# A change to a kernel

A Trainium2 kernel in Tile. Each change is traced through the code before it is run; then its result is given, and at the end why.

## The kernel

This version passes the check below. Parts that the changes do not touch are left out, as marked.

~~~python
from contextlib import ExitStack
import concourse.bass as bass
import concourse.tile as tile
from concourse import mybir
from concourse._compat import with_exitstack
from concourse.masks import make_identity
F32 = mybir.dt.float32
F32R = mybir.dt.float32r
F16 = mybir.dt.float16
BF = mybir.dt.bfloat16
I32 = mybir.dt.int32
AF = mybir.ActivationFunctionType
# ... lines 13 to 17 left out
P = 128
NEG_SLOPE = 0.2
EPS = 1e-16
LN_EPS = 1e-5
BIG = float(2**100)
NOWHERE = 1 << 13
GRP = 8
def _index(ap):
    return bass.IndirectOffsetOnAxis(ap=ap, axis=0)
SL = 17
CAP = SL * P
SLF = 14
FRONT = 256
BACK = CAP + P + 256
WINDOW = ((0,), (0,), (0,), (0, 1), (0, 1), (1,), (1,), (1, 2), (1, 2), (1, 2), (2,), (2, 3), (2, 3), (2, 3),
# ... lines 33 to 38 stand in the diff
    tc: tile.TileContext,
    x: bass.AP,
    src: bass.AP,
    dst: bass.AP,
    etype: bass.AP,
    layers,
    out: bass.AP,
):
    nc = tc.nc
    N, D = x.shape
    R = layers[0]["W"].shape[0]
    E = src.shape[0]
    NB = (N + P - 1) // P
    NP = NB * P
# ... lines 53 to 55 left out
    H1 = l1["H"]
    F1 = D // H1
    EP = 125
    ET = E // EP
    assert EP * ET == E and D % P == 0 and H1 == 4 and l2["H"] == 1 and R == 3
    RW = D + 4
    HW = RW // 2
    CW = F1 + 1
    LL = FRONT + E + BACK
    NK = (NB - 1) * SL + SLF
    V, S, G, T = nc.vector, nc.scalar, nc.gpsimd, nc.tensor
    OOB = float(1 << 20)
    dram = ctx.enter_context(tc.tile_pool(name="fdram", bufs=1, space=DRAM))
    keep = ctx.enter_context(tc.tile_pool(name="keep", bufs=1))
    first_rows = {0: 0, 1: 1, 2: 2}
    ed_d = dram.tile([4, LL], F32, name="ed_d")
# ... lines 72 to 74 left out
    kt1 = dram.tile([NP * R, 4], F32, name="kt1")
    xb_d = dram.tile([NP + P, D], F32, name="xb_d")
    q1_d = dram.tile([NP + P, H1 * R * 3], BF, name="q1_d")
    w2_d = dram.tile([R * DT * P, 2 * D], F32, name="w2_d")
    ident = keep.tile([P, P], F32, name="fident")
    make_identity(nc, ident)
    row = keep.tile([P, P], F32, name="frow")
    G.iota(row, pattern=[[1, P]], base=0, channel_multiplier=0, allow_small_or_imprecise_dtypes=True)
    col = keep.tile([P, 1], F32, name="fcol")
    G.iota(col, pattern=[[0, 1]], base=0, channel_multiplier=1, allow_small_or_imprecise_dtypes=True)
# ... lines 85 to 100 left out
    dl = keep.tile([P, NB, SL + 1], F32, name="fdl")
    rel = keep.tile([P, NB, SL], F32, name="rel")
    pall = keep.tile([P, NB, SL, H1], F32, name="pall")
# ... lines 104 to 113 left out
    class Buffers:
        def __init__(self):
# ... lines 116 to 118 left out
            self.at = {}
        def __getitem__(self, key):
            t = share[self.at[key]]
            return t if key[0] == "row" else t[:, :D]
        def want(self, *key):
            self.waiting.insert(0, key)
            self.go()
        def free(self, *key):
            self.spare.append(self.at.pop(key))
            self.go()
        def go(self):
            while self.waiting and self.spare:
                key = self.waiting.pop(0)
                self.at[key] = self.spare.pop(0)
                kind, i = key
                if kind == "W":
                    nc.sync.dma_start(self[key], l1["W"].rearrange("r (t p) f -> (r t) p f", p=P)[i])
                elif kind == "x":
                    n = min(P, N - i * P)
                    nc.sync.dma_start(self[key][:n], x[i * P:i * P + n, :])
    def prepare(work, bank, wide, half):
# ... lines 140 to 158 left out
        V.tensor_scalar(dB, di, BIG, None, op0=ALU.mult)
        store(ed_d[1], dB)
        for a, lo_, n in ((front, 0, FRONT), (pad, FRONT + E, BACK)):
            G.dma_start(ed_d[:, lo_:lo_ + n].rearrange("r (p k) -> p r k", p=P), a)
# ... lines 163 to 166 left out
        V.scalar_tensor_tensor(rx, si, float(R), ti, op0=ALU.mult, op1=ALU.add)
        store(ed_d[0], rx)
        yield
        win = wide[:EP, :ET + P]
        c = ed_d[1:2, FRONT:FRONT + 1]
# ... lines 172 to 175 left out
        store(ed_d[2], tf)
# ... lines 177 to 196 left out
        store(ed_d[3], df)
# ... lines 198 to 200 left out
        T.matmul(pc[:1, :2], ones, cnt, start=True, stop=True)
        V.tensor_copy(bad, pc[:1, :2])
        yield
    def transposes(psum, blocks):
        pts = []
        for i in range(DT // 2):
            pt = psum.tile([P, 2, 2 * P], F32, name=f"pt{i}", bufs=2)
            for f in range(2):
                for c, a in enumerate(blocks):
                    T.transpose(pt[:, f, c * P:(c + 1) * P], a[:, (2 * i + f) * P:(2 * i + f + 1) * P], ident)
            pts.append(pt)
        return pts
    def split_parts(work, pts, w, name="t"):
        parts = []
        for i, pt in enumerate(pts):
            H, L = (work.tile([P, 2, w if name != "t" else 2 * P], F32R, name=f"{name}{s}{i}",
                              bufs=2 if name == "t" else 1) for s in "HL")
            S.copy(H[:, :, :w], pt[:, :, :w])
            V.tensor_sub(L[:, :, :w], pt[:, :, :w], H[:, :, :w].bitcast(F32))
            parts.append((H, L))
        return parts
    def times(to, a, parts):
        w = to.shape[-1]
        n = 0
        for i, hl in enumerate(parts):
            for t in hl:
                for f in range(2):
                    T.matmul(to, a[:, 2 * i + f, :], t[:, f, :w], start=(n == 0), stop=(n == 2 * DT - 1))
                    n += 1
    def weights_kq(buf, work, psum, bank, kqr, wk, kqs, wH, wL, nodes, more):
# ... lines 231 to 236 left out
        def turn(m):
            raw = [buf["W", 2 * m + c] for c in range(2)]
            pts = transposes(psum, raw)
            for c in range(2):
                i = 2 * m + c
                S.copy(wH[:, i, :D], raw[c])
# ... lines 243 to 245 left out
        def product(m, parts):
# ... lines 247 to 250 left out
            S.copy(sm[:16], pk[:16, :2 * P])
            return r, t, sm
        def place(r, t, sm):
            pb = bank[:, 2 * P:]
            for c in range(2):
                T.transpose(pb[:, c * 16:(c + 1) * 16], sm[:16, c * P:(c + 1) * P], ident[:16, :16])
# ... lines 257 to 265 left out
        for m in range(M + 2):
            if m < M:
                got[m] = turn(m)
# ... lines 269 to 274 left out
    def nodes_kq(buf, pre, work, psum, bank, wk, kqs, wH, wL, qq, more, edges_ready):
# ... lines 276 to 278 left out
        def turn(m):
# ... lines 280 to 286 left out
        def product(m, parts):
# ... lines 288 to 291 left out
            S.copy(sm[:48, :w], pk[:48])
            return sm
        def place(m, sm):
# ... lines 295 to 298 left out
            for c in range(nb):
                T.transpose(pb[:, c * 48:(c + 1) * 48], sm[:48, c * P:(c + 1) * P], ident[:48, :48])
            g = work.tile([P, 2, 48], F32, name="g48", bufs=2)
            S.copy(g[:, :nb], pb[:, :48 * nb].rearrange("p (c k) -> p c k", c=nb))
            kk = pre.tile([P, 2, R, H1], F32, name="kk", bufs=2)
# ... lines 304 to 306 left out
            (G if m < NCH - 4 else nc.sync).dma_start(
                kt1[b * P * R:(b + nb) * P * R, :].rearrange("(c p r) h -> p c r h", c=nb, r=R), kk[:, :nb])
# ... lines 309 to 311 left out
        def first(i):
            g, i = divmod(i, 3)
            r, c = divmod(g, 2)
            if i == 0 and c == 0:
                buf.want("row", r)
# ... lines 317 to 319 left out
            for t in (2 * i, 2 * i + 1):
                for n, (a, w) in enumerate(((tH, wH), (tH, wL), (tL, wH))):
                    T.matmul(po[g][:, :HALF], a[:, t % 2, :], w[:, r * DT + t, c * HALF:(c + 1) * HALF],
# ... lines 323 to 325 left out
            o = buf["row", r]
            if c == 0:
                G.memset(o.rearrange("p (h f) -> p h f", h=H1)[:, :, F1:CW], 1.0)
            S.copy(o.rearrange("p (h f) -> p h f", h=H1)[:, 2 * c:2 * c + 2, :F1],
                   po.pop(g)[:, :HALF].rearrange("p (h f) -> p h f", h=2))
            if c == 1:
                nc.scalar.dma_start(tab1[:P * R, :].rearrange("(p r) f -> p r f", r=R)[:, r, :], o)
                buf.free("row", r)
# ... lines 334 to 340 left out
        def begin(m):
            if m in (-5, 0):
                got[len(got)] = turn(len(got))
            fill(early.get(m, 0))
# ... lines 345 to 347 left out
        for m in range(1, NCH + 2):
            if m >= NCH:
                place(m - 2, prod.pop(m - 2))
            elif m > 1:
                got[m] = turn(m)
# ... lines 353 to 360 left out
    def base(b):
        return SLF + (b - 1) * SL if b else 0
    def slots(b):
        return SL if b else SLF
    def slot(k):
        return divmod(k - SLF + SL, SL) if k >= SLF else (0, k)
    def rounds(b):
        return [[j for j in r if j < slots(b)] for r in ROUNDS]
    regs = {}
    def gather_rows(to, tab, b, j):
        i = ridx[:, b]
        if b in first_rows:
            i = rfirst[:, first_rows[b]]
        return G.indirect_dma_start(out=to, out_offset=None, in_=tab, in_offset=_index(i[:, j:j + 1]),
                                    bounds_check=NP * R - 1, oob_is_err=False)
    def start(b, into):
        if b == 0:
            return 0
        if b not in into:
            into[b] = nc.sync.value_load(starts[0:1, 0, b:b + 1], min_val=0, max_val=E)
        return into[b]
# ... lines 382 to 385 left out
    def at(t, rw, off, ap, s):
        c = t[rw:rw + 1, bass.ds(s + (FRONT + off), 1)]
        return bass.AP(tensor=c.tensor, offset=c.offset, ap=ap)
    a_st = {}
    xs = {}
    def a_load(pre, b):
        s = a_st[b] = {}
        r0 = start(b, regs)
        s["T"] = pre.tile([3 * (SL + 1), P], F32, name="T", bufs=2)
        nc.sync.dma_start(s["T"], at(ed_d, 0, 0, [[LL, 3], [P, SL + 1], [1, P]], r0))
    def a_load2(work, b):
        s = a_st[b]
        r0 = start(b, regs)
        s["sT"] = work.tile([P, CAP], BF, name="sT", bufs=2)
        nc.sync.dma_start(s["sT"], at(dr_d, 0, 0, [[0, P], [1, CAP]], r0))
        s["q"] = work.tile([P, H1 * R * 3], BF, name="q1", bufs=2)
        nc.sync.dma_start(s["q"], nodes(b, q1_d))
    def x_load(pre, b, to=None):
        n = min(P, N - b * P)
        xs[b] = pre.tile([P, D], F32, name="xr", bufs=1) if to is None else to[:, :D]
# ... lines 406 to 417 left out
    def phase1(pre, work, psum, wH, wL, qq):
        kts = [work.tile([P, SL, H1], F32, name=f"kt{i}", bufs=1) for i in range(3)]
        als = [work.tile([P, SL + 2, H1], F32, name=f"al{i}", bufs=1) for i in range(2)]
        for t in als + kts:
            V.memset(t, 0.0)
        rows = share[:3]
        for t in rows:
            V.memset(t.rearrange("p (h f) -> p h f", h=H1)[:, :, F1:CW], 1.0)
        st = a_st
        gathered = {}
        behind = mybir.DependencyInfo(mybir.DependencyClass.Sync, mybir.DependencyReason.DATA)
        def a_window(b):
            s = st[b]
            s["f"] = work.tile([H1 * SL, 3 * P + 1], F32, name="w", bufs=2)
            nc.sync.dma_start(s["f"], at(ed_d, 3, -P - 1, [[P, SL], [0, H1], [1, 3 * P + 1]], start(b, regs)))
        def a_index(b):
# ... lines 434 to 436 left out
            T.transpose(pT[:, :n], s["T"], ident[:n, :n])
        def a_index2(b):
            pT = st[b]["pi"]
            c = SL + 1
            V.tensor_scalar(dl[:, b, :], pT[:, c:2 * c], 1.0 / BIG, n_all[:, b:b + 1], op0=ALU.mult,
                            op1=ALU.subtract)
            inv = work.tile([P, SL], F32, name="inv", bufs=2)
            V.tensor_scalar(inv, dl[:, b, :SL], float(P), OOB, op0=ALU.is_ge, op1=ALU.mult)
# ... lines 445 to 451 left out
        def a_next(b):
            s = st[b]
            pT = s["pi"]
            T.matmul(pT[:, 64:65], ident[0:1, 0:1].to_broadcast([1, P]), dl[0:1, b, slots(b):slots(b) + 1],
# ... lines 456 to 462 left out
            V.tensor_scalar(junk, dl[:, b, :SL], own, 0.0, op0=ALU.is_lt, op1=ALU.add, accum_out=s["cnt"])
        def a_next2(b):
            s = st[b]
            pT = s["pi"]
            T.matmul(pT[:, 66:67], rel3[:, 1, 0:1].to_broadcast([P, P]), s["cnt"], start=True, stop=True)
# ... lines 468 to 482 left out
        def a_gather(b, j):
            gathered[b, j] = gather_rows(kts[b % 3][:, j, :], kt1, b, j).ins
        def a_q(b):
            s = st[b]
            V.tensor_scalar(s["sT"], s["sT"], cols[:, b:b + 1], None, op0=ALU.is_equal)
# ... lines 488 to 491 left out
        def a_q2(b):
            s = st[b]
            pq = psum.tile([P, 2, 512], F32, name="pq", bufs=1)
            nq = H1 * R * 3
            hs = (SL + 1) // 2
            for j in range(SL):
                T.matmul(pq[:, j // hs, (j % hs) * nq:(j % hs + 1) * nq], s["sT"][:, j * P:(j + 1) * P],
                         s["q"], start=True, stop=True)
            s["pq"] = pq
        def a_q3(b):
            s = st[b]
            pq = s["pq"]
            nq = H1 * R * 3
            hs = (SL + 1) // 2
            tq = work.tile([P, SL, H1, R * 3], F32, name="tq", bufs=1)
            for c in range(2):
                n = min(hs, SL - c * hs)
# ... lines 509 to 515 stand in the diff
            a = work.tile([P, SL, H1], F32, name="a", bufs=2)
            V.tensor_add(a, s["qe"], kts[b % 3])
            s["al"] = als[b % 2]
            V.scalar_tensor_tensor(s["al"][:, 1:SL + 1, :], a, NEG_SLOPE, a, op0=ALU.mult, op1=ALU.max)
        def a_max(b):
            s = st[b]
            pa = psum.tile([P, 512], F32, name="pa", bufs=1)
            for c in range(3):
                T.transpose(pa[:H1 * SL, c * P:(c + 1) * P],
                            s["al"].rearrange("p j h -> p (j h)")[:, c * H1:(c + SL) * H1], ident)
            s["pa"] = pa
        def a_scan(b):
            s = st[b]
            pa, f = s["pa"], s["f"]
            F, B = (share[i][:H1 * SL, b % 2 * HW:b % 2 * HW + n] for i, n in ((7, 3 * P), (8, 2 * P)))
            V.tensor_tensor_scan(F, f[:, 0:3 * P], pa[:H1 * SL, :3 * P], -3e38, op0=ALU.add, op1=ALU.max)
            V.tensor_tensor_scan(B[:, ::-1], f[:, P + 1:3 * P + 1][:, ::-1], F[:, P:3 * P][:, ::-1], -3e38,
                                 op0=ALU.add, op1=ALU.max)
            s["e"] = work.tile([H1 * SL, P], F32, name="e", bufs=2)
            V.tensor_sub(s["e"], pa[:H1 * SL, P:2 * P], B[:, :P])
            S.activation(s["e"], s["e"], AF.Exp)
        def a_back(b):
            s = st[b]
            T.transpose(s["pa"][:, 3 * P:3 * P + H1 * SL], s["e"], ident[:H1 * SL, :H1 * SL])
        def a_put(b):
            V.tensor_copy(pall[:, b].rearrange("p j h -> p (j h)"), st.pop(b)["pa"][:, 3 * P:3 * P + H1 * SL])
# ... lines 542 to 545 left out
        def d_turn(b):
            xr = xs.pop(b)
            xt[b] = work.tile([P, 2, DT, P], F32R, **spare.get(b, dict(name="xT", bufs=2)))
            pt = psum.tile([P, 2, 512], F32, name="px", bufs=1)
            for t in range(DT):
                T.transpose(pt[:, t // 3, (t % 3) * P:(t % 3 + 1) * P], xr[:, t * P:(t + 1) * P], ident)
            p3 = pt[:, :, :3 * P]
            st["x", b] = xr, p3
        def d_split(b):
            xr, p3 = st.pop(("x", b))
            xT = xt[b].rearrange("p s (c t) n -> p s c (t n)", c=2)
            S.copy(xT[:, 0], p3)
            V.tensor_sub(xT[:, 1], p3, xT[:, 0].bitcast(F32))
            xb = share[4][:, :D]
            V.tensor_add(xb, xr, b2r)
            nc.sync.dma_start(xb_d[b * P:(b + 1) * P, :], xb)
        def d_group(n, b, r, c):
            g, k = divmod(n, 6)
            po = psum.tile([P, 512], F32, name="po", bufs=2)
            xT = xt[b]
            n = 0
            for t in range(DT):
                i = r * DT + t
                sl = slice(c * HALF, (c + 1) * HALF)
# ... lines 570 to 577 stand in the diff
        def d_row(b, r, c):
            po = st.pop(("po", b, r, c))
            if c == 0:
                n_rows.append(b)
            o = rows[len(n_rows) % 3]
            to = o.rearrange("p (h f) -> p h f", h=H1)[:, 2 * c:2 * c + 2, :F1]
            S.copy(to, po[:, :HALF].rearrange("p (h f) -> p h f", h=2))
            if c == 1:
                nc.sync.dma_start(
                    tab1[b * P * R:(b + 1) * P * R, :].rearrange("(p r) f -> p r f", r=R)[:, r, :], o)
                if b == 1:
# ... lines 589 to 598 left out
        def w_split(i):
            w = w2.pop(i)
            hl = work.tile([P, 2, D], F32R, name="w2hl", bufs=1)
            S.copy(hl[:, 0, :], w)
            V.tensor_sub(hl[:, 1, :], w, hl[:, 0, :].bitcast(F32))
            for s in range(2):
                j = work.tile([P, D], BF, name="w2j", bufs=1)
                V.scalar_tensor_tensor(j, w, 1.0, kq2[:, s, :], op0=ALU.mult, op1=ALU.mult,
# ... lines 607 to 615 left out
        q1s = work.tile([P, NB, H1 * R, 3], BF, name="q1s", bufs=1)
        split3([q1s[:, :, :, i] for i in range(3)], qq.rearrange("p b h r -> p b (h r)"), work, [P, NB, H1 * R])
        nc.sync.dma_start(q1_d[:NP, :].rearrange("(b p) k -> p b k", p=P), q1s.rearrange("p b k s -> p b (k s)"))
        nc.sync.dma_start(q1_d[NP:, :], als[0].rearrange("p j h -> p (j h)")[:, :H1 * R * 3 // 2].bitcast(BF))
        d_turn(1)
        d_split(1)
        x_load(pre, 2)
        for b in range(2):
            a_load2(work, b)
        def a_gathers(b):
            for j in range(slots(b)):
                a_gather(b, j)
        def a_loads(b):
            a_load(pre, b)
        def a_loads2(b):
            a_load2(work, b)
# ... lines 632 to 651 stand in the diff
                ev.setdefault(6 * b + d, []).append((f, NB - 1 if f is x_next and b == GB else b + o))
        for n in range(max(ev) + 1):
            for f, b in ev.get(n, ()):
                f(b)
            b, i = divmod(n, 6)
            if n == 2:
                nc.sync.dma_start(share[3][:, :D], x[:P, :])
            if n == 8:
                V.tensor_add(share[4][:, :D], share[3][:, :D], b2r)
                nc.sync.dma_start(xb_d[:P, :], share[4][:, :D])
            m = n - 6 * (GB - 1)
# ... lines 663 to 676 left out
            if n < len(groups):
                d_group(n, *groups[n])
            if 0 < n <= len(groups):
                d_row(*groups[n - 1])
    def phase2(work, psum, wH, wL):
        bias1 = work.tile([P, D], F32, name="fbias1", bufs=1)
        nc.sync.dma_start(bias1, l1["b"][None, :].to_broadcast([P, D]))
        last_w2 = second_weights(R - 1, wH, wL)
        gs = share + [work.tile([P, RW], F32, name=f"g{i}", bufs=1) for i in range(5)]
        NG = len(gs)
        rows = [work.tile([P, RW], F32, name=f"r2_{i}", bufs=1) for i in range(3)]
        for t in rows:
            V.memset(t[:, D + 2:D + 3], 1.0)
            V.memset(t[:, D + 3:], 0.0)
# ... lines 691 to 696 stand in the diff
        def gather(k):
            gather_rows(gs[k % NG], tab1, *in_turn(k))
# ... lines 699 to 707 stand in the diff
            b, j = in_turn(k)
            n = [i for i, r in enumerate(rounds(b)) if r[-1] == j]
            batch = [x for x in (BATCHES if b else [[m] for m in range(len(ROUNDS))]) if n and n[0] == x[-1]]
            if not batch:
                return
            if batch[0][0] == 0:
                blk[b] = {"acc": psum.tile([P, 2, 512], F32, name="acc", bufs=2)}
            acc = blk[b]["acc"]
            o = [(i, t) for r in rounds(b) for i in r for t in WINDOW[i]]
            for m, h in ((m, h) for m in batch[0] for h in range(H1)):
                c = slice(h % 2 * CW, (h % 2 + 1) * CW)
                for i, t in o:
                    if i not in rounds(b)[m]:
                        continue
                    u = [x for x, y in o if y == t]
                    sel, g = st[b, i]
                    T.matmul(acc[32 * t:32 * t + 32, h // 2, c], sel[:, h, 32 * (t - WINDOW[i][0]):][:, :32],
                             g[:, h * CW:(h + 1) * CW], start=(i == u[0] and h % 2 == 0), stop=(i == u[-1]),
                             skip_group_check=True)
        def e_y(b):
# ... lines 728 to 733 left out
            for h in range(H1):
                f = slice(h * F1, (h + 1) * F1)
                V.scalar_tensor_tensor(y[:, f], acc[:, h // 2, h % 2, :F1], rz[:, h // 2, h % 2:h % 2 + 1],
                                       bias1[:, f], op0=ALU.mult, op1=ALU.add)
        def e_x(b):
            s = blk[b]
            s["ey"] = work.tile([P, D], F32, name="ey", bufs=1)
            S.activation(s["ey"], s["y"], AF.Exp)
        def e_first(b):
# ... lines 743 to 748 left out
            ey = s["ey"] = work.tile([P, D], F32, name="ey", bufs=1)
            for h in range(H1):
                f = slice(h * F1, (h + 1) * F1)
                V.scalar_tensor_tensor(y[:, f], acc[:, h // 2, h % 2, :F1], rz[:, h // 2, h % 2:h % 2 + 1],
                                       bias1[:, f], op0=ALU.mult, op1=ALU.add)
                if h % 2:
                    f = slice(h // 2 * HALF, (h // 2 + 1) * HALF)
                    S.activation(ey[:, f], y[:, f], AF.Exp)
            for c in range(2):
                f = slice(c * HALF, (c + 1) * HALF)
                V.tensor_scalar(ey[:, f], ey[:, f], 1.0, -1.0, op0=ALU.min, op1=ALU.add)
                V.scalar_tensor_tensor(ey[:, f], y[:, f], 0.0, ey[:, f], op0=ALU.max, op1=ALU.add)
        def e_h(b):
            s = blk[b]
            V.tensor_scalar(s["ey"], s["ey"], 1.0, -1.0, op0=ALU.min, op1=ALU.add)
            V.scalar_tensor_tensor(s["ey"], s["y"], 0.0, s["ey"], op0=ALU.max, op1=ALU.add)
        def e_t(b):
            s = blk[b]
            pt = psum.tile([P, 2, 512], F32, name="pt", bufs=1)
            s["hT"] = work.tile([P, 2, DT, P], F32R, name="hT", bufs=2)
            for t in range(DT):
                T.transpose(pt[:, t // 3, (t % 3) * P:(t % 3 + 1) * P], s["ey"][:, t * P:(t + 1) * P], ident)
            s["pt"] = pt
        def e_s(b):
            s = blk[b]
            p3 = s["pt"][:, :, :3 * P]
            hT = s["hT"].rearrange("p s (c t) n -> p s c (t n)", c=2)
            S.copy(hT[:, 0], p3)
        def e_s2(b):
            s = blk[b]
            p3 = s["pt"][:, :, :3 * P]
            hT = s["hT"].rearrange("p s (c t) n -> p s c (t n)", c=2)
            V.tensor_sub(hT[:, 1], p3, hT[:, 0].bitcast(F32))
        def d_part(b, r, c, i):
# ... lines 783 to 788 left out
            for t in (2 * i, 2 * i + 1):
                for n, (k, w) in enumerate(((0, wH), (0, wL), (1, wH))):
                    T.matmul(po[:, :wd], hT[:, k, t, :], w[:, r * DT + t, sl], start=(t == 0 and n == 0),
                             stop=(t == DT - 1 and n == 2))
        def d_row(b, r, c):
# ... lines 794 to 797 left out
            S.copy(o[:, c * HW:c * HW + wd], po[:, :wd])
# ... lines 799 to 806 left out
        ev = {}
        def when(k, f, *a):
            ev.setdefault(k, []).append((f, a))
        LAG = 5
        first = SLF + LAG - 1
        for d, f in ((3, e_t), (3, e_s), (3, e_s2)):
            when(first + d, f, order[0])
        for i, b in enumerate(order):
            e = SLF + i * SL + LAG
            if i > 0:
                for d, f in ((0, e_y), (1, e_x), (2, e_h), (3, e_t), (4, e_s), (4, e_s2)):
                    when(e + d, f, b)
            e += 6
            for m in range(6 * R):
                rc = divmod(m // 3, 2)
                k = e + m * SL // (6 * R) if i else first + 5 + m * (SL + 3) // (6 * R)
                when(k, d_part, b, *rc, m % 3)
# ... lines 824 to 832 stand in the diff
                sums(k - LAG)
            if k == first:
                e_first(order[0])
            if 0 <= k - LAG + 2 < NK:
                high(k - LAG + 2)
            for f, a in ev.get(k, []):
                f(*a)
            if k == NK + LAG:
                for b in range(len(xbs)):
                    x_load3(b)
    def x_load3(b):
        nc.sync.dma_start(xbs[b % len(xbs)], nodes(b, xb_d))
    def phase3(work, psum):
        for i in range(2):
            xbs.append(work.tile([P, D], F32, name=f"xb3_{i}", bufs=1))
# ... lines 848 to 860 left out
        V.tensor_copy(row_p, row)
        def gather(k):
            b, j = slot(k)
            gather_rows(gs[:, k % NG, :], tab2, b, j)
        def a_load(b):
            s = blk[b] = {}
            r0 = start(b, regs)
            s["f"] = work.tile([SL, 3 * P + 1], F32, name="f", bufs=2)
            nc.sync.dma_start(s["f"], at(ed_d, 3, -P - 1, [[P, SL], [1, 3 * P + 1]], r0))
            s["d"] = work.tile([1, CAP], BF, name="d", bufs=2)
            nc.sync.dma_start(s["d"], at(dr_d, 0, 0, [[CAP, 1], [1, CAP]], r0))
        def a_spread(b, i):
            s = blk[b]
            if i == 0:
                s["sT"] = work.tile([P, CAP], BF, name="sT", bufs=1)
            n = min(4, SL - 4 * i) * P
            bc = psum.tile([P, 512], F32, name="bc", bufs=1)
            T.matmul(bc[:, :n], one, s["d"][:, 4 * i * P:4 * i * P + n], start=True, stop=True)
# ... lines 879 to 882 left out
            V.tensor_scalar(s["sT"][:, 4 * i * P:4 * i * P + n], bc[:, :n], cols[:, b:b + 1], None, op0=ALU.is_equal)
# ... lines 884 to 889 left out
        def a_q2(b):
# ... lines 891 to 893 left out
            for j in range(SL):
                T.matmul(pq[:, j * nq:(j + 1) * nq], s["sT"][:, j * P:(j + 1) * P],
                         q2s[:, b].rearrange("p r s -> p (r s)"), start=True, stop=True)
        def a_q3(b):
# ... lines 898 to 900 left out
            s["qe"] = work.tile([P, SL], F32, name="qe", bufs=2)
            V.tensor_reduce(s["qe"], oh, AX.X, ALU.add)
        def a_alpha(b):
# ... lines 904 to 906 left out
            while i < slots(b):
                c = (base(b) + i) % NG
                n = min(slots(b) - i, NG - c)
                V.tensor_add(a[:, i:i + n], s["qe"][:, i:i + n], gs[:, c:c + n, HALF])
                i += n
            if i < SL:
                V.tensor_copy(a[:, i:], s["qe"][:, i:])
            al = als[b % 2]
            V.scalar_tensor_tensor(al[:, 1:SL + 1], a, NEG_SLOPE, a, op0=ALU.mult, op1=ALU.max)
        def a_turn(b):
            pa = blk[b]["pa"] = psum.tile([P, 512], F32, name="pa", bufs=1)
            for c in range(3):
                T.transpose(pa[:SL, c * P:(c + 1) * P], als[b % 2][:, c:c + SL], ident)
        def a_scan(b):
            s = blk[b]
            pa, f = s["pa"], s["f"]
            F = work.tile([SL, 3 * P], F32, name="F", bufs=1)
            V.tensor_tensor_scan(F, f[:, 0:3 * P], pa[:SL, :3 * P], -3e38, op0=ALU.add, op1=ALU.max)
            B = work.tile([SL, 2 * P], F32, name="B", bufs=1)
            V.tensor_tensor_scan(B[:, ::-1], f[:, P + 1:3 * P + 1][:, ::-1], F[:, P:3 * P][:, ::-1], -3e38,
                                 op0=ALU.add, op1=ALU.max)
            s["e"] = work.tile([SL, P], F32, name="e", bufs=2)
            V.tensor_sub(s["e"], pa[:SL, P:2 * P], B[:, :P])
        def a_exp(b):
            e = blk[b]["e"]
            S.activation(e, e, AF.Exp)
        def a_back(b):
            s = blk[b]
            T.transpose(s["pa"][:, 3 * P:3 * P + SL], s["e"], ident[:SL, :SL])
        def a_put(b):
            s = blk[b]
            s["p"] = work.tile([P, SL], F32, name="p2", bufs=3)
            V.tensor_copy(s["p"], s["pa"][:, 3 * P:3 * P + SL])
        def high(b, n):
            for j in rounds(b)[n]:
                p = blk[b]["p"][:, j:j + 1]
                lo, hi = WINDOW[j][0] * 32, WINDOW[j][-1] * 32 + 32
                sel = work.tile([P, hi - lo], F32, name=f"selp{hi - lo}", bufs=9 if hi - lo == 32 else 8)
                V.tensor_scalar(sel, row_p[:, lo:hi], dl[:, b, j:j + 1], p, op0=ALU.is_equal, op1=ALU.mult)
                st[b, j] = sel
        def sums(b, n):
# ... lines 948 to 951 left out
            for c in range(2):
                for j, t in o:
                    if j not in rounds(b)[n]:
                        continue
                    u = [x for x, y in o if y == t]
                    T.matmul(acc[32 * t:32 * t + 32, c, :HW], st[b, j][:, 32 * (t - WINDOW[j][0]):][:, :32],
                             gs[:, (base(b) + j) % NG, c * HW:(c + 1) * HW], start=(j == u[0]), stop=(j == u[-1]))
        def windows():
# ... lines 960 to 966 left out
            d = dl[:, :, :SL]
# ... lines 968 to 975 left out
        def windows2(out_):
            po = psum.tile([P, 512], F32, name="bc", bufs=1)
            T.matmul(po[:1, :1], out_, rel3[:, 1, 0:1], start=True, stop=True)
            V.tensor_add(bad[:, 0:1], bad[:, 0:1], po[:1, :1])
            V.tensor_add(flag, bad[:, 0:1], bad[:, 1:2])
        def e_y(b):
# ... lines 982 to 988 left out
            V.scalar_tensor_tensor(yc, acc[:, :, :HALF], rz, yc, op0=ALU.mult, op1=ALU.add)
# ... lines 990 to 999 left out
        def e_sd(b):
            sd = blk[b]["sd"]
            S.activation(sd, sd, AF.Sqrt)
        spare = work.tile([1, 1], F32, name="spare", bufs=1)
        V.memset(spare, 1.0)
        def e_ready():
            S.activation(spare, spare, AF.Exp)
        def e_low(b):
# ... lines 1008 to 1011 left out
            V.scalar_tensor_tensor(s["low"], s["mv"][:, 0:1], -1.0, sd, op0=ALU.mult, op1=ALU.mult)
        def e_out(b):
            s = blk[b]
            y = s["y"]
            S.activation(y, y, AF.Identity, bias=s["low"], scale=s["sd"])
# ... lines 1017 to 1019 left out
            elif b == 0:
# ... lines 1021 to 1024 left out
            if b > 0:
                tc.add_manual_dep(i.ins, stored[-1].name, whole_dep, reason="the next group's rows go over this one's")
            stored.append(i.ins)
        ev = {}
        def when(k, f, *a):
            ev.setdefault(k, []).append((f, a))
        LAG = SL + 10
        for b in range(NB):
            when(max(base(b) - 12, 0), a_load, b)
            q = base(b) - 4 if b > 1 else 2 + 12 * b
            for i in range(5):
                when(q + 2 * i, a_spread, b, i)
                when(q + 1 + 2 * i, a_spread2, b, i)
            for d, f in ((10, a_q), (11, a_q2), (12, a_q3)):
                when(q + d, f, b)
            e = base(b) + slots(b)
            for d, f in ((2, a_alpha), (3, a_turn), (4, a_scan), (5, a_exp), (6, a_back), (7, a_put)):
                when(e + d, f, b)
            s = base(b) + LAG + max(slots(b) - SL, -1)
            for n in range(len(ROUNDS)):
                when(s + n - 2, high, b, n)
                when(s + n if b != NB - 2 else NK + (4 if n < 2 else 7), sums, b, n)
            s += len(ROUNDS)
            if b + len(xbs) < NB:
                when(s + 30, x_load3, b + len(xbs))
            if b == NB - 2:
                s = NK + 14
            for d, f in ((0, e_y), (1, e_n), (4, e_sd), (5, e_low), (7, e_out)):
                when(s + d, f, b)
        when(base(NB - 1) + SL, e_ready)
        for k in range(max(ev) + 1):
            if k < NK:
                gather(k)
            for f, a in ev.get(k, []):
# ... lines 1059 to 1063 left out
    with tc.manual_schedule():
        with tc.tile_pool(name="share", bufs=1) as pool:
            share = [pool.tile([P, RW], F32, name=f"share{i}") for i in range(9)]
            two = pall.rearrange("p b j h -> p (b j h)")
            xbs = [t[:, :D] for t in share] + [two[:, i * D:(i + 1) * D] for i in range(2)]
            with tc.tile_pool(name="wbuf", bufs=1) as wbuf:
                wH = wbuf.tile([P, R * DT, D + 2], F32R, name="wH")
                wL = wbuf.tile([P, R * DT, D + 2], F32R, name="wL")
                with tc.tile_pool(name="pre", bufs=1) as pre:
                    qq = pre.tile([P, NB, H1, R], F32, name="qq")
                    with tc.tile_pool(name="work0", bufs=1) as work, tc.tile_pool(
                        name="psum0", bufs=1, space=PSUM
                    ) as psum:
# ... lines 1077 to 1083 left out
                        kqr = work.tile([P, DT, 2, H1], F32, name="kqr", bufs=1)
# ... lines 1085 to 1094 left out
                    with tc.tile_pool(name="work1", bufs=1) as work, tc.tile_pool(
                        name="psum1", bufs=1, space=PSUM
                    ) as psum:
# ... lines 1098 to 1113 left out
):
    nc = tc.nc
    N, D = x.shape
    R = layers[0]["W"].shape[0]
    E = src.shape[0]
    NB = (N + P - 1) // P
    NP = NB * P
    DT = D // P
    HALF = D // 2
    EP = 125
    ET = E // EP
    assert EP * ET == E and D % P == 0
    NS = (E + NB * P) // P + 1
# ... lines 1127 to 1129 left out
    dram = ctx.enter_context(tc.tile_pool(name="dram", bufs=1, space=DRAM))
    const = ctx.enter_context(tc.tile_pool(name="const", bufs=1))
    wpool = ctx.enter_context(tc.tile_pool(name="wpool", bufs=1))
    ident = const.tile([P, P], F32, name="ident")
    make_identity(nc, ident)
    ident16 = const.tile([P, P], BF, name="ident16")
    nc.vector.tensor_copy(ident16, ident)
    row = const.tile([P, P], F32, name="row")
    nc.gpsimd.iota(row, pattern=[[1, P]], base=0, channel_multiplier=0,
                   allow_small_or_imprecise_dtypes=True)
    col = const.tile([P, 1], F32, name="col")
    nc.gpsimd.iota(col, pattern=[[0, 1]], base=0, channel_multiplier=1,
                   allow_small_or_imprecise_dtypes=True)
    rec = const.tile([P, NS, 4], I32, name="rec")
    dl = const.tile([P, NS], F32, name="dl")
# ... lines 1145 to 1148 left out
    def load_weights(ly):
        H = ly["H"]
# ... lines 1151 to 1161 left out
    def attention_weights(ly, w, kq, work, psum):
        H = ly["H"]
        for r in range(R):
            for t in range(DT):
                wT = work.tile([P, DT, P], F32, name="wT")
                for g in range(2):
                    pt = psum.tile([P, 512], F32, name="pt")
                    for j in range(3):
                        nc.tensor.transpose(pt[:, j * P:(j + 1) * P], w[:, t, r, g, j * P:(j + 1) * P], ident)
                    nc.scalar.copy(wT[:, 3 * g:3 * g + 3, :].rearrange("p a b -> p (a b)"), pt[:, :3 * P])
# ... lines 1172 to 1176 left out
    def table_rows(ly, work):
        H = ly["H"]
        F = D // H
        rows = [work.tile([P, D + 2 * H], F32, name=f"row{i}", bufs=1) for i in range(3)]
        for t in rows:
            nc.vector.memset(t[:, 0:H * (F + 1)].rearrange("p (h f) -> p h f", h=H)[:, :, F:F + 1], 1.0)
        return rows
    def dense(ly, block, w, rows, tab, qtab, work, psum, before=None):
        H = ly["H"]
        F = D // H
# ... lines 1187 to 1191 left out
        for b in range(NB):
# ... lines 1193 to 1197 left out
            for g in range(2):
                pt = psum.tile([P, 512], F32, name="pt")
                for j in range(3):
                    nc.tensor.transpose(pt[:, j * P:(j + 1) * P], xb[:, (3 * g + j) * P:(3 * g + j + 1) * P], ident)
                nc.scalar.copy(xT[:, 3 * g:3 * g + 3, :].rearrange("p a b -> p (a b)"), pt[:, :3 * P])
            qt = work.tile([P, R, 4], F32, name="qt", bufs=2)
            for r in range(R):
                o = rows[n_rows % 3]
                n_rows += 1
                for c in range(2):
# ... lines 1208 to 1213 left out
                    else:
                        to = o[:, c * HC * (F + 1):(c + 1) * HC * (F + 1)].rearrange(
                            "p (h f) -> p h f", h=HC)[:, :, :F]
# ... lines 1217 to 1225 left out
    def count_edges(prep):
# ... lines 1227 to 1240 left out
        nc.vector.scalar_tensor_tensor(erec[:, :, 0], eti, float(NP), srci, op0=ALU.mult, op1=ALU.add)
        nc.vector.scalar_tensor_tensor(erec[:, :, 1], eti, float(NP), dsti, op0=ALU.mult, op1=ALU.add)
# ... lines 1243 to 1261 left out
    def place_edges(prep, psum, erec, oh, s, cnt, below, ones):
# ... lines 1263 to 1274 left out
        base = prep.tile([EP, NB], F32, name="base")
# ... lines 1276 to 1283 left out
        lo = prep.tile([EP, ET], I32, name="lo")
        hi = prep.tile([EP, ET], I32, name="hi")
        nc.vector.tensor_single_scalar(lo, pi, P - 1, op=ALU.bitwise_and)
        nc.vector.tensor_single_scalar(hi, pi, 7, op=ALU.logical_shift_right)
        to = prep.tile([EP, ET], I32, name="to")
        nc.vector.scalar_tensor_tensor(to, lo, float(NS), hi, op0=ALU.mult, op1=ALU.add)
# ... lines 1290 to 1306 left out
        for b in range(NB):
            at, end = start[:, b:b + 1], start[:, b + 1:b + 2]
# ... lines 1309 to 1313 left out
        nc.vector.scalar_tensor_tensor(last, sb, float(P), last, op0=ALU.mult, op1=ALU.add)
        nc.vector.tensor_scalar(dest, last, col, None, op0=ALU.add)
        return scattered
    def read_slots(prep, psum, scattered):
        i = nc.gpsimd.dma_start(rec, rec_d.rearrange("(p k) c -> p k c", k=NS))
        whole = mybir.DependencyInfo(mybir.DependencyClass.Sync, mybir.DependencyReason.DATA)
        for j in scattered:
            tc.add_manual_dep(i.ins, j.name, whole, reason="every record is in place")
# ... lines 1322 to 1332 left out
    def edges(ly, tab, qtab, agg, work, psum):
        H = ly["H"]
        F = D // H
# ... lines 1336 to 1343 left out
        def load(k):
# ... lines 1345 to 1352 left out
        def scores(k):
            s = st[k]
            al = work.tile([P, H], F32, name="al", bufs=7)
            nc.vector.tensor_add(al, s["g"][:, RW - H:RW], s["q"][:, :H])
            nc.vector.scalar_tensor_tensor(al, al, NEG_SLOPE, al, op0=ALU.mult, op1=ALU.max)
            sT = work.tile([P, P], F32, name="sT", bufs=6)
# ... lines 1359 to 1361 left out
            sel = work.tile([P, P], F32, name="sel", bufs=7)
            nc.vector.tensor_scalar(sel, row, dl[:, k:k + 1], None, op0=ALU.is_equal)
            s.update(al=al, sT=sT, pen=pen, sel=sel)
        def by_node(k):
            s = st[k]
            pa = psum.tile([P, H, P], F32, name="pa", bufs=2)
            for h in range(H):
                nc.tensor.matmul(pa[:, h, :], s["al"][:, h:h + 1].to_broadcast([P, P]), ident, is_transpose=True,
                                 start=(h == 0), stop=False, skip_group_check=True)
# ... lines 1371 to 1376 left out
            nc.vector.tensor_reduce(tm, s["pa"], AX.X, ALU.max)
# ... lines 1378 to 1389 left out
            nc.tensor.matmul(pm, s["sT"], s["m"], start=True, stop=True)
# ... lines 1391 to 1394 left out
            nc.vector.tensor_sub(ex, s["al"], s["pm"])
# ... lines 1396 to 1446 left out
    def per_node(ly, n, a, plus, work):
        H = ly["H"]
        F = D // H
# ... lines 1450 to 1472 left out
    with tc.tile_pool(name="prep", bufs=1) as prep, tc.tile_pool(name="dwork", bufs=2) as work, tc.tile_pool(
# ... lines 1474 to 1566 left out
~~~

## The check

Each version is built for the chip and then run in the instruction-level simulator with its race detector on. The run must end, and the outputs must be finite and agree with the reference within bounds. A version can fail by a data race, a semaphore race, a deadlock, NaN or inf, wrong values, a read of memory that it has not written, or a refusal by the build. The simulator fills memory that was never written with NaN and refuses most reads of bytes that still belong to an earlier tile. Tile gives a tile its slot at its first write; tiles of one tag take their slots in the order in which the code first writes them, while other ready work may be reordered; a deadlock over slots is found when the kernel is built.

## Change 1, to the kernel above

~~~diff
--- before.py
+++ after.py
@@ -33,6 +33,8 @@
           (3,), (3,), (3,))
 ROUNDS = ((0, 7, 15), (1, 8, 16), (2, 9, 14), (3, 11), (4, 12), (5, 13), (6, 10))
 BATCHES = ((0, 1, 2), (3, 4, 5, 6))
+LATE = 4
+KEYS = 4
 @with_exitstack
 def kernel_body(
     ctx: ExitStack,
@@ -509,7 +511,7 @@
                 V.tensor_tensor(tq[:, c * hs:c * hs + n],
                                 pq[:, c, :n * nq].rearrange("p (j h k) -> p j h k", j=n, h=H1),
                                 s["oh"][:, c * hs:c * hs + n, None, :].to_broadcast([P, n, H1, R * 3]), op=ALU.mult)
-            s["qe"] = work.tile([P, SL, H1], F32, name="qe", bufs=2)
+            s["qe"] = work.tile([P, SL, H1], F32, name="qe", bufs=2) if b < NB - LATE else pall[:, b]
             V.tensor_reduce(s["qe"], tq, AX.X, ALU.add)
         def a_alpha(b):
             s = st[b]
@@ -570,8 +572,8 @@
                 for s, w in ((0, wH), (0, wL), (1, wH)):
                     m = T.matmul(po[:, :HALF], xT[:, s, t, :], w[:, i, sl], start=(n == 0), stop=(n == 3 * DT - 1))
                     if n % 6 == 0:
-                        tc.add_manual_dep(m.ins, gathered[g, (3 * k + n // 6) * slots(g) // 18].name, behind,
-                                          reason="an even load")
+                        tc.add_manual_dep(m.ins, gathered[slot((18 * g + 3 * k + n // 6) * NE // (3 * len(groups)))].name,
+                                          behind, reason="an even load")
                     n += 1
             st["po", b, r, c] = po
         n_rows = []
@@ -632,20 +634,39 @@
         def x_next(b):
             x_load(pre, b)
         GB = NB - 4
+        NE = base(NB - LATE)
         groups = [(b, r, c) for b in range(1, GB) for r in range(R) for c in range(2)]
         groups += [(b, r, c) for r in range(R) for b in range(GB, NB) for c in range(2)]
         ev = {}
         chain = ((-6, a_index), (-6, a_index2), (-5, a_gathers), (-5, a_next), (-4, a_next2))
+        turn = [base(b) * len(groups) // NE for b in range(NB - LATE)]
         for b in range(1, NB):
             for d, f in chain:
-                ev.setdefault(6 * b + d + (b == 1), []).append((f, b))
+                if f is not a_gathers:
+                    ev.setdefault(6 * b + d + (b == 1), []).append((f, b))
+                elif b < NB - LATE:
+                    ev.setdefault(max(turn[b] + d, 6 * b + d + (b == 1)), []).append((f, b))
         steps = ((-10, a_loads), (-9, a_loads2), (1, a_q), (2, a_q2),
                  (2, a_window), (3, a_q3), (4, a_alpha), (5, a_max), (6, a_scan), (7, a_back), (8, a_put))
+        taken = [n + 2 for n in turn]
+        for b in range(NB - LATE, NB):
+            n = 6 * b + 2
+            while min(abs(n - t) for t in taken) < 2:
+                n += 1
+            taken.append(n)
+            turn.append(n - 2)
         for b in reversed(range(NB)):
             for d, f in steps:
-                d += 2 * (d >= 4 and b < 8) + (b == 2 and d == -10)
-                if 6 * b + d >= 0:
-                    ev.setdefault(6 * b + d, []).append((f, b))
+                if b >= NB - LATE and (d >= 4 or f is a_window):
+                    continue
+                if d == -10:
+                    n = 6 * b + d + (b == 2)
+                elif d == -9:
+                    n = turn[b] - (9 if b < 12 else 4)
+                else:
+                    n = turn[b] + d + 2 * (d >= 4)
+                if n >= 0:
+                    ev.setdefault(n, []).append((f, b))
         ev[6 * NB - 10].append((lambda b: a_last(), 0))
         for b in range(2, GB + 1):
             for d, f, o in ((-8, d_turn, 0), (-7, d_split, 0), (-7, x_next, 1)):
@@ -691,6 +712,41 @@
         st = {}
         blk = {}
         order = range(NB)
+        kts = [work.tile([P, SL, H1], F32, name=f"kt{i}", bufs=1) for i in range(2)]
+        for t in kts:
+            V.memset(t, 0.0)
+        al = work.tile([P, SL + 2, H1], F32, name="al", bufs=1)
+        V.memset(al, 0.0)
+        keys = [(b, j) for b in range(NB - LATE, NB) for j in range(SL)]
+        late = {}
+        def key(b, j):
+            gather_rows(kts[b % 2][:, j, :], kt1, b, j)
+        def l_load(b):
+            t = work.tile([P, D], F32, name="y", bufs=1)[:H1 * SL]
+            late["f"], late["e"] = t[:, :3 * P + 1], t[:, 3 * P + 1:4 * P + 1]
+            nc.sync.dma_start(late["f"], at(ed_d, 3, -P - 1, [[P, SL], [0, H1], [1, 3 * P + 1]], start(b, regs)))
+        def l_alpha(b):
+            kt = kts[b % 2]
+            V.tensor_add(kt, kt, pall[:, b])
+            V.scalar_tensor_tensor(al[:, 1:SL + 1, :], kt, NEG_SLOPE, kt, op0=ALU.mult, op1=ALU.max)
+        def l_max(b):
+            late["pa"] = psum.tile([P, 2, 512], F32, name="pt", bufs=1)[:, 0, :]
+            for c in range(3):
+                T.transpose(late["pa"][:H1 * SL, c * P:(c + 1) * P],
+                            al.rearrange("p j h -> p (j h)")[:, c * H1:(c + SL) * H1], ident)
+        def l_scan(b):
+            pa, f, e = late["pa"], late["f"], late["e"]
+            t = work.tile([P, D], F32, name="ey", bufs=1)[:H1 * SL]
+            F, B = t[:, :3 * P], t[:, 3 * P:5 * P]
+            V.tensor_tensor_scan(F, f[:, 0:3 * P], pa[:H1 * SL, :3 * P], -3e38, op0=ALU.add, op1=ALU.max)
+            V.tensor_tensor_scan(B[:, ::-1], f[:, P + 1:3 * P + 1][:, ::-1], F[:, P:3 * P][:, ::-1], -3e38,
+                                 op0=ALU.add, op1=ALU.max)
+            V.tensor_sub(e, pa[:H1 * SL, P:2 * P], B[:, :P])
+            S.activation(e, e, AF.Exp)
+        def l_back(b):
+            T.transpose(late["pa"][:, 3 * P:3 * P + H1 * SL], late["e"], ident[:H1 * SL, :H1 * SL])
+        def l_put(b):
+            V.tensor_copy(pall[:, b].rearrange("p j h -> p (j h)"), late["pa"][:, 3 * P:3 * P + H1 * SL])
         def in_turn(k):
             b, i = slot(k)
             return b, [j for r in rounds(b) for j in r][i]
@@ -699,9 +755,9 @@
         def high(k):
             b, j = in_turn(k)
             lo, hi = WINDOW[j][0] * 32, WINDOW[j][-1] * 32 + 32
-            sel = work.tile([P, H1, 64], F32, name="selp", bufs=12)
+            sel = work.tile([P, H1, hi - lo], F32, name=f"selp{hi - lo}", bufs=8 if hi - lo == 32 else 7)
             for h in range(H1):
-                V.tensor_scalar(sel[:, h, :hi - lo], row[:, lo:hi], dl[:, b, j:j + 1], pall[:, b, j, h:h + 1],
+                V.tensor_scalar(sel[:, h, :], row[:, lo:hi], dl[:, b, j:j + 1], pall[:, b, j, h:h + 1],
                                 op0=ALU.is_equal, op1=ALU.mult)
             st[b, j] = sel, gs[k % NG]
         def sums(k):
@@ -824,9 +880,17 @@
                 if m % 3 == 2:
                     when(k + 1, d_row, b, *rc)
             when(e + 2 + SL, d_q, b)
+        at_key = {base(2 + i // KEYS) + 13: keys[i // KEYS * KEYS:i // KEYS * KEYS + KEYS]
+                  for i in range(0, len(keys), KEYS)}
+        for i in range(LATE):
+            e = base(2 + (SL * (i + 1) - 1) // KEYS + 2) + LAG
+            for d, f in ((5, l_load), (6, l_alpha), (7, l_max), (8, l_scan), (10, l_back), (11, l_put)):
+                when(e + d, f, NB - LATE + i)
         for k in range(max(ev) + 1):
             if k < NK:
                 gather(k)
+            for i in at_key.get(k, ()):
+                key(*i)
             if k in (19, 20, 23, 26, 28):
                 next(last_w2, None)
             if 0 <= k - LAG < NK:
~~~

### Trace

1. The diff, hunk by hunk.
   - Constants: `LATE = 4`, `KEYS = 4`.
   - a_q3: for `b >= NB - LATE`, `qe` becomes `pall[:, b]` instead of tag "qe".
   - d_group: the manual dependency now names `gathered[slot(...)]`, scaled by NE.
   - Phase 1 schedule: `turn`, `taken`. Late blocks lose a_gathers, a_window, and alpha through put; a_loads2 moves. Among the tags touched: sT, q1, w, a, e; PSUM pq, pa.
   - Phase 2: new kt0, kt1, al; functions key and l_*; tags y and ey, PSUM tag pt.
   - high: `selp` splits into selp32 (8) and selp64 (7).
   - Phase 2 schedule: `at_key` and the l_* events.

2. Sizes. `pt[:, t // 3, (t % 3) * P...]` gives DT=6, D=768, F1=192. `two[:, D:2D]` must fit NB*17*4 floats, so NB is at least 23. NB itself is not printed; NB=24 is used as the sample. Then NK=405, GB=20, NE=base(20)=337, groups=19*6+24=138.

3. Does d_group ever name a gather not yet issued? At group n the slot is at most (3n+2)*337//414. For n=0 it is 1, in block 0; for n=137 it is 413*337//414=336, and slot(336)=(19,16), which exists. Block b is first needed near n=turn[b]. turn = 0,5,12,19,26,...,124,131. Gathers for b=1 go out at n=2, b=2 at 7, b=19 at 126, each before the group. The ev list runs before d_group within an n. Block 0's gathers are in left-out lines, and the old code named them too. No missing key.

4. kts in phase 1 has three tiles. alpha(b) is at turn[b]+6, and the next gathers on the same tile are at turn[b+3]-5. For b=0: 6 then 14; middle b=10: 74 then 84. The program order is preserved and Tile orders the WAR.

5. PSUM pq, bufs=1. q2 times: ...,112,119,126,133 for b=16..19. Late: b=20 tries 122 (distances 3 and 4), accepted; b=21 gets 128; b=22 tries 134, one from 133, moves to 135; b=23 gets 140. q3 follows q2 by one, and the next q2 is at least two away. It closes. pa: max at turn+7, put at turn+10; the smallest spacing, 5, gives max(1)=12 after put(0)=10. w: window(b+2) is at least turn+14, after scan at turn+8.

6. sT and q1, bufs=2. Loads: b=2 at 3 (block 0 done at 2), b=3 at 10 (block 1 done at 7), b=12 at 78 (block 10 done at 70). Late mixture: 17 at 113, 20 at 116, 18 at 120, 21 at 122, 19 at 127, 22 at 129, 23 at 134. At 122, sT of 18 and 20 are live, and q2(20) is also at 122; `for b in reversed(range(NB))` puts load2(21) first. Is this a cycle? The load waits on the SP queue for q2(20) on TensorE. q2(20) needs sT(20), loaded at 116 and compared at 121, and pq, freed by q3(17) at 120. None of these sits behind that load on SP. Row stores queued behind it hold only rows used later. The load is late, not circular.

7. Same-n order on VectorE: a_q(21) and a_q3(18) both fall at 127, and a_q(22) with a_q3(19) at 134, the higher block first. If `oh` were a one-buffer tile written in a_q, a_q(21) would wait for a reader behind it on VectorE. The lines that allocate `oh` and its bufs are left out. The printed lines give no failure; this stays an open risk.

8. qe in pall: shape [P,SL,H1] equals the tile's. a_put no longer writes those blocks in phase 1. l_alpha reads `pall[:, b]`, written by tensor_reduce, so the bytes are initialised. `ev[6 * NB - 10]` is ev[134], which a_next2(23) creates.

9. Phase 2 keys: 68 keys in 17 groups at base(2..18)+13 = 44,61,...,316. Block 20's last key (index 16) is at base(6)+13=112; l_alpha(20) at base(8)+5+6=144; block 22's first key (index 34) at base(10)+13=180, on the same kt. Block 21: last key 180, alpha 212, block 23's first key 248. Block 22: last key 248, alpha 280. Block 23: last key 316, alpha 348, put 353. high for block 20 starts at 340, its put was at 149; block 23's high starts at 391. Every pall block is replaced before use. Out-of-range gather lanes hold memset zeros or the earlier finite sum, masked by the window term.

10. Shared tags, bufs=1. Main block events at base(i+1)+5+d: y 0 to 2, ey 1 to 3, pt 3 to 4. Late ones at the same phase: y from +5 (load) to +10 (back), pt +7 to +11, ey +8. Next main y is at +17. No overlap and no cycle. Widths: f is 385 columns, e is columns 385:513, F and B reach 640, all within 768. PSUM: 384 plus 68 = 452 of 512 columns, one bank, as the Trainium skill's PSUM page limits a matmul output.

11. Operands. VectorE takes one PSUM input in each scan and in the subtraction, which the PSUM page allows. SBUF operands all start at partition 0, so the quadrant hazard does not arise. `al` edge rows are zeroed and alpha writes 1:SL+1. l_load runs on sync, where the block registers were loaded by a_load.

12. selp split. Turn order is 0,7,15,1,8,16,2,9,14 | 3,11,4,12,5,13,6,10. Before the first batch is summed, one item of lookahead is live: narrow 6, wide 3+1=4. Second batch: wide 5, narrow 3+1=4. Limits are 8 and 7. sums slices 32 columns, valid for width 32. Space: 12*1024=12288 bytes becomes 4096+7168=11264, and the additions are 272+272+304=848, so the pool shrinks.

13. Weighing. No printed line gives a race, an unwritten read or a lost value. The riskiest new access is the out-of-order reuse of two-buffer sT at 122, closed by q2(20) depending on nothing behind the SP load. The unseen `oh` buffering leaves some deadlock risk. The forecast is a pass.

Verdict before the run: it passes the check (chance of passing: 73 in 100).

### Result

The version passed the check.

## Why change 1 passed

A near version deadlocked:

~~~text
DeadlockException: Deadlock detected!
Tile sT_7275 (needed by I-7276, InstDMACopy from kernel.py::402) is waiting for a slot of tag 'sT' (without tag= or offset=, a tile's tag is its name) of pool 'work1' (bufs=2); all of that tag's slots are held by sT_6945, sT_7113.
If the tiles on a line above must be live at the same time, raise bufs= for their tag or give some of them another tag.
  line 1606, in kernel: with _tile.TileContext(nc) as tc:
~~~

From that version to this one (the hunks that bear on the fault; 3 others are left out):

~~~diff
--- before.py
+++ after.py
@@ -640,17 +640,30 @@
         ev = {}
         chain = ((-6, a_index), (-6, a_index2), (-5, a_gathers), (-5, a_next), (-4, a_next2))
+        turn = [base(b) * len(groups) // NE for b in range(NB - LATE)]
         for b in range(1, NB):
             for d, f in chain:
-                if f is not a_gathers or b < NB - LATE:
+                if f is not a_gathers:
                     ev.setdefault(6 * b + d + (b == 1), []).append((f, b))
+                elif b < NB - LATE:
+                    ev.setdefault(max(turn[b] + d, 6 * b + d + (b == 1)), []).append((f, b))
         steps = ((-10, a_loads), (-9, a_loads2), (1, a_q), (2, a_q2),
                  (2, a_window), (3, a_q3), (4, a_alpha), (5, a_max), (6, a_scan), (7, a_back), (8, a_put))
+        taken = [n + 2 for n in turn]
+        for b in range(NB - LATE, NB):
+            n = 6 * b + 2
+            while min(abs(n - t) for t in taken) < 2:
+                n += 1
+            taken.append(n)
+            turn.append(n - 2)
         for b in reversed(range(NB)):
             for d, f in steps:
                 if b >= NB - LATE and (d >= 4 or f is a_window):
                     continue
-                n = 6 * b + d + (b == 2 and d == -10)
-                if b < NB - LATE and d >= -9:
-                    n = base(b) * len(groups) // NE + d + 2 * (d >= 4)
+                if d == -10:
+                    n = 6 * b + d + (b == 2)
+                elif d == -9:
+                    n = turn[b] - (9 if b < 12 else 4)
+                else:
+                    n = turn[b] + d + 2 * (d >= 4)
                 if n >= 0:
                     ev.setdefault(n, []).append((f, b))
~~~

The place most likely to break is tag `sT` (bufs=2), filled by `a_load2` on the sync queue and released after `a_q2`. The code decides it: slots go in order of first write, and a load waiting for one holds later sync work.

N is not printed; with NB=24 assumed, the passing version loads blocks 17, 20, 18, 21, 19, 22, 23 at n=113, 116, 120, 122, 127, 129, 134. Their `a_q2` calls stand at 119, 122, 126, 128, 133, 135, 140. Each load finds a slot whose reader was already issued, or (block 21) is issued in the same n. The line is `n = turn[b] - (9 if b < 12 else 4)`, with `turn` also set for late blocks.

The near version used -9 everywhere and 6b for late blocks. Its loads 20, 18, 21, 19, 22, 23 stood at 111, 115, 117, 122, 123, 129, while the needed readers stood at 112, 119, 122, 126, 128, 133. Loads thus ran up to five groups ahead. The message names exactly this tag, with both slots held. The link that closes the cycle is likely the store of `xb` in `d_split`, queued on sync behind the waiting load: the next `d_split`'s `V.tensor_add(xb, xr, b2r)` waits for it and stands on VectorE ahead of the `a_q` that the reader needs; the message does not name it.

On a chip. No chip run of this version is shown, and a pass in the simulator leaves that open.

The trace in hindsight. Right for the right reason: step 6 decided it, listing the `sT` loads against their readers and finding the load of block 21 late but not circular. Its numbers recount correctly for NB=24. One detail of step 11 is false: the second scan reads `f` and `F`, both in SBUF, so only the first scan and the subtraction take a PSUM input; the conclusion that no instruction takes two still holds. Step 2 assumed NB, which is not printed. Step 7 rested on the left-out allocation of `oh`; the pass settles that its order does not deadlock the build here. Step 9's two `kt` tiles are also needed: with a single `kt`, block 21's keys, which start at 112, would overwrite block 20's before `l_alpha` of block 20 at 144 (read from the code, not run). The passing version does not have that fault.

To carry over. When a schedule mixes blocks running at two rates through one small tag, list the loads in first-write order and check that each one's slot has a reader already issued, or one that needs nothing queued behind the waiting load.
